# A change to a kernel

A Trainium2 kernel in raw Bass. Each change is traced through the code before it is run; then its result is given, and at the end why.

## The reference

~~~python
import numpy as np
import jax
import jax.numpy as jnp
def _softmax(x, axis=-1):
    return jax.nn.softmax(x, axis=axis)
def _gelu(x):
    return jax.nn.gelu(x, approximate=True)
def _silu(x):
    return jax.nn.silu(x)
def _sigmoid(x):
    return jax.nn.sigmoid(x)
def _layernorm(x, axis=-1, eps=1e-05):
    m = jnp.mean(x, axis=axis, keepdims=True)
    v = jnp.var(x, axis=axis, keepdims=True)
    return (x - m) / jnp.sqrt(v + eps)
def _scatter_add(tgt, idx, src, axis=0):
    return tgt.at[idx].add(src)
def _segment_sum(src, seg, n):
    return jax.ops.segment_sum(src, seg, n)
kernel_name = 'mk_macaron_d1_jaxref_r4_0318c1'
def setup_inputs(seed: int=0):
    np.random.seed(seed)
    _w = jnp.asarray
    def _L0_attn_setup():
        import jax, jax.numpy as jnp
        import numpy as np
        NUM_HEADS = 16
        ROPE_BASE = 10000.0
        QK_GAIN_INIT = 12.0
        EPS = 1e-06
        ROPE_MASK = jnp.asarray(np.tile([1.0, 0.0], NUM_HEADS // 2), dtype=jnp.float32)
        def _rope_cos_sin(seqlen, head_dim, dtype):
            half = head_dim // 2
            inv_freq = ROPE_BASE ** (-jnp.arange(0, half, dtype=jnp.float32) / half)
            theta = jnp.arange(seqlen, dtype=jnp.float32)[:, None] * inv_freq[None, :]
            return (jnp.cos(theta).astype(dtype), jnp.sin(theta).astype(dtype))
        def _apply_rope(t, cos, sin):
            d2 = t.shape[-1] // 2
            t1, t2 = (t[..., :d2], t[..., d2:])
            c = cos[None, :, None, :]
            s = sin[None, :, None, :]
            return jnp.concatenate([t1 * c - t2 * s, t1 * s + t2 * c], axis=-1)
        def _unit_norm(t):
            return t * jax.lax.rsqrt(jnp.sum(t * t, axis=-1, keepdims=True) + EPS)
        key = jax.random.key(seed)
        k0, k1, k2 = jax.random.split(key, 3)
        B, S, Dm = (2, 512, 512)
        x = jax.random.normal(k0, (B, S, Dm), dtype=jnp.float32)
        w_qkv = jax.random.normal(k1, (Dm, 3 * Dm), dtype=jnp.float32) * Dm ** (-0.5)
        w_out = jax.random.normal(k2, (Dm, Dm), dtype=jnp.float32) * Dm ** (-0.5)
        q_gain = jnp.full((NUM_HEADS,), QK_GAIN_INIT, dtype=jnp.float32)
        return {'x': x, 'w_qkv': w_qkv, 'w_out': w_out, 'q_gain': q_gain}
    _L0_attn_in = _L0_attn_setup()
    def _L0_ffn_setup():
        import jax, jax.numpy as jnp
        import numpy as np
        DIM_IN = 512
        DIM_HIDDEN = 2048
        key = jax.random.key(seed)
        k_x, k_g, k_u, k_d = jax.random.split(key, 4)
        s_in = 1.0 / np.sqrt(DIM_IN)
        s_hid = 1.0 / np.sqrt(DIM_HIDDEN)
        x = jax.random.normal(k_x, (4, 512, DIM_IN), dtype=jnp.float32)
        w_gate = jax.random.uniform(k_g, (DIM_HIDDEN, DIM_IN), jnp.float32, -s_in, s_in)
        w_up = jax.random.uniform(k_u, (DIM_HIDDEN, DIM_IN), jnp.float32, -s_in, s_in)
        w_down = jax.random.uniform(k_d, (DIM_IN, DIM_HIDDEN), jnp.float32, -s_hid, s_hid)
        return {'x': x, 'w_gate': w_gate, 'w_up': w_up, 'w_down': w_down}
    _L0_ffn_in = _L0_ffn_setup()
    _d = {'L0_attn_x': _L0_attn_in['x'], 'L0_attn_w_qkv': _L0_attn_in['w_qkv'], 'L0_attn_w_out': _L0_attn_in['w_out'], 'L0_attn_q_gain': _L0_attn_in['q_gain'], 'L0_ffn_w_gate': _L0_ffn_in['w_gate'], 'L0_ffn_w_up': _L0_ffn_in['w_up'], 'L0_ffn_w_down': _L0_ffn_in['w_down']}
    _x0 = _d['L0_attn_x']
    _d['L0_attn_x'] = jax.random.normal(jax.random.fold_in(jax.random.key(seed), 1), (8, 512, 512), dtype=_x0.dtype)
    del _x0
    return _d
def reference(L0_attn_x, L0_attn_w_qkv, L0_attn_w_out, L0_attn_q_gain, L0_ffn_w_gate, L0_ffn_w_up, L0_ffn_w_down):
    def _L0_attn_ref(x, w_qkv, w_out, q_gain):
        import jax, jax.numpy as jnp
        import numpy as np
        NUM_HEADS = 16
        ROPE_BASE = 10000.0
        QK_GAIN_INIT = 12.0
        EPS = 1e-06
        ROPE_MASK = jnp.asarray(np.tile([1.0, 0.0], NUM_HEADS // 2), dtype=jnp.float32)
        def _rope_cos_sin(seqlen, head_dim, dtype):
            half = head_dim // 2
            inv_freq = ROPE_BASE ** (-jnp.arange(0, half, dtype=jnp.float32) / half)
            theta = jnp.arange(seqlen, dtype=jnp.float32)[:, None] * inv_freq[None, :]
            return (jnp.cos(theta).astype(dtype), jnp.sin(theta).astype(dtype))
        def _apply_rope(t, cos, sin):
            d2 = t.shape[-1] // 2
            t1, t2 = (t[..., :d2], t[..., d2:])
            c = cos[None, :, None, :]
            s = sin[None, :, None, :]
            return jnp.concatenate([t1 * c - t2 * s, t1 * s + t2 * c], axis=-1)
        def _unit_norm(t):
            return t * jax.lax.rsqrt(jnp.sum(t * t, axis=-1, keepdims=True) + EPS)
        B, S, Dm = x.shape
        H = NUM_HEADS
        D = Dm // H
        qkv = (x @ w_qkv).reshape(B, S, 3, H, D)
        q, k, v = (qkv[:, :, 0], qkv[:, :, 1], qkv[:, :, 2])
        q = _unit_norm(q)
        k = _unit_norm(k)
        cos, sin = _rope_cos_sin(S, D, x.dtype)
        m = ROPE_MASK[None, None, :, None]
        q = m * _apply_rope(q, cos, sin) + (1.0 - m) * q
        k = m * _apply_rope(k, cos, sin) + (1.0 - m) * k
        logits = jnp.einsum('bshd,bthd->bhst', q, k) * q_gain[None, :, None, None]
        causal = jnp.tril(jnp.ones((S, S), dtype=bool))
        logits = jnp.where(causal[None, None], logits, jnp.finfo(logits.dtype).min)
        attn = jax.nn.softmax(logits, axis=-1)
        y = jnp.einsum('bhst,bthd->bshd', attn, v).reshape(B, S, Dm)
        return y @ w_out
    def _L0_ffn_ref(x, w_gate, w_up, w_down):
        import jax, jax.numpy as jnp
        import numpy as np
        DIM_IN = 512
        DIM_HIDDEN = 2048
        gate = jnp.einsum('bsd,hd->bsh', x, w_gate)
        up = jnp.einsum('bsd,hd->bsh', x, w_up)
        gated = jax.nn.silu(gate) * up
        return jnp.einsum('bsh,dh->bsd', gated, w_down)
    x = L0_attn_x
    x = x + 0.5 * _L0_ffn_ref(_layernorm(x, axis=-1), L0_ffn_w_gate, L0_ffn_w_up, L0_ffn_w_down)
    x = x + _L0_attn_ref(_layernorm(x, axis=-1), L0_attn_w_qkv, L0_attn_w_out, L0_attn_q_gain)
    x = x + 0.5 * _L0_ffn_ref(_layernorm(x, axis=-1), L0_ffn_w_gate, L0_ffn_w_up, L0_ffn_w_down)
    return x
_drawn_inputs = setup_inputs
def setup_inputs(seed=0):
    import zlib
    import numpy as np
    out = dict(_drawn_inputs(seed))
    spreads = {'L0_attn_q_gain': (12.0, 0.2)}
    factors = {}
    for name, (base, spread) in spreads.items():
        noise = np.random.default_rng([zlib.crc32(name.encode()), seed]).standard_normal(out[name].shape)
        drawn = base * np.exp(spread * noise) if base else spread * noise
        out[name] = jnp.asarray(drawn.astype(out[name].dtype))
    for name, factor in factors.items():
        out[name] = (out[name] * factor).astype(out[name].dtype)
    return out
~~~

## The kernel

This version passes the check below. Parts that the changes do not touch are left out, as marked.

~~~python
import concourse.bass as bass
from concourse import mybir
from concourse.alu_op_type import AluOpType as ALU
ACT = mybir.ActivationFunctionType
AX_X = mybir.AxisListType.X
RMAX = bass.bass_isa.ReduceOp.max
F32, F16, BF16, I32 = mybir.dt.float32, mybir.dt.float16, mybir.dt.bfloat16, mybir.dt.int32
P = 128
B, S, D, H = 8, 512, 512, 16
HD = D // H
HID = 2048
KC = D // P
TT = S // P
HC = HID // P
HH = H // 2
TH = S // 2
GH = 4
ST = 3 * HD
MR = 2 * GH
VW = 2 * HD + 2
# ... lines 21 to 27 left out
def build(nc, x, w_qkv, w_out, q_gain, w_gate, w_up, w_down, rope, out):
    def sb(name, cols, dt):
        return nc.alloc_sbuf_tensor(name, [P, cols], dt)
    WG = sb("WG", 2 * KC * HID, F16)[:, :].rearrange("p (s k n) -> p s k n", s=2, k=KC)
    WU = sb("WU", 2 * KC * HID, F16)[:, :].rearrange("p (s k n) -> p s k n", s=2, k=KC)
    WD = sb("WD", 2 * HC * D, F16)[:, :].rearrange("p (s k n) -> p s k n", s=2, k=HC)
    WQ = sb("WQ", 2 * KC * 3 * D, F16)[:, :].rearrange("p (s k n) -> p s k n", s=2, k=KC)
# ... lines 35 to 41 stand in the diff
    arena = sb("arena", at, F32)
    def words(name, first=0, n=None):
        a, size = place[name]
        n = size - first if n is None else n
        assert first + n <= size
        return arena[:, a + first:a + first + n]
    def halves(name, first=0, n=None):
        return words(name, first, n).bitcast(F16)
    xa = words("xa").rearrange("p (t d) -> p t d", t=TT)
    xb = words("xb").rearrange("p (t d) -> p t d", t=TT)
    X = [xa, xb]
# ... lines 53 to 58 left out
    QT = halves("qt").rearrange("p (h n) -> p h n", h=HH)
    KT = halves("kt").rearrange("p (h n) -> p h n", h=HH)
    V = halves("v").rearrange("p (t h c) -> p t h c", t=TT, h=HH)
    P32 = words("work", 0, SW)
    PHI = halves("work", SW, SW // 2)
    PLO = halves("work", SW + SW // 2, SW // 2)
    Yf = words("work", 2 * SW, TT * P).rearrange("p (t h c) -> p t h c", t=TT, h=GH)
    qs = [words("work", D * i, D) for i in range(2)]
# ... lines 67 to 78 stand in the diff
    RAWO = WQflat[:, 0:KC * D]
    ident = sb("ident", P, F32)
    ident16 = sb("ident16", P, F16)
    identb = sb("identb", P, BF16)
# ... lines 83 to 96 stand in the diff
    gpow = sb("gpow", 3, F32)
    grec = sb("grec", 3, F32)
    gscale = sb("gscale", 3, F32)
    unscale = sb("unscale", 4, F32)
    stat = sb("stat", 6 * TT, F32)
    mv = sb("mv", 2 * TT, F32)
    var2 = sb("var2", TT, F32)
# ... lines 104 to 107 left out
    rn = sb("rn", 4 * HH, F32)
# ... lines 109 to 115 left out
    def ps16(b):
        return psum[:, b * 512:(b + 1) * 512].bitcast(F16)
    QSEG = {3: 0, 2: 512, 0: 896, 1: 1024}
    KSEG = {0: 0, 1: 512, 3: 896, 2: 1024}
    QBANKS, KBANKS = ((3,), (2, 0), (1,)), ((0,), (1, 3), (2,))
    PCOLS = (slice(0, 512), slice(512, SW))
    names = """c_in raw0 raw1 raw2 raw3 down_in qkv_in out_in c_made wscaled wsent w_tr w_hi w_lo
# ... lines 123 to 129 stand in the diff
    STEPS = 2 * HC
    FFNS = [(0, 0), (1, 0), (0, 1)] + sum(([(b, 0), (b - 1, 1)] for b in range(2, B)), []) + [(B - 1, 1)]
    steps = [(b, f, i) for b, f in FFNS for i in range(STEPS)]
    place_of_step = {step: j for j, step in enumerate(steps)}
    def ffn_units(j):
        n = len(steps)
        down = [("down", j - 2)] if j >= 2 else []
        gate, up = ([[("gate", j)], [("up", j)]] if j < n else ([], []))
# ... lines 138 to 147 left out
    def order():
        o = []
        pieces = [piece for j in range(len(steps) + 2) for piece in ffn_units(j)]
        first_piece = {}
        for n, piece in enumerate(pieces):
# ... lines 153 to 159 stand in the diff
                return
            for stage in stages:
                seen[stage] = at[0]
                o.append(stage)
                held[0] = stage[0] == "values" or held[0] and stage[0] != "y out"
# ... lines 165 to 176 left out
        def piece(light=True):
            if at[0] == len(pieces) or goal["count"] is not None:
                return
            for name, j in [stage for stage in pieces[at[0]] if stage[0] == "gate"]:
                b, f, i = steps[j]
                while i % HC == 0 and ("split", b, 2 * f, 2 * (i // HC) + 1) not in seen:
                    _, stages = side.pop(0)
# ... lines 184 to 192 stand in the diff
                    normalize(at[0] + LOAD, b + 2, 0, (2 * th, 2 * th + 1))
            if True:
                beside()
        def fill(n, light=True):
            if goal["count"] is not None:
                goal["count"] += n
                return
            now = max(at[0], goal["now"])
            goal["now"] = now + (goal["end"] - now) * n / goal["beats"]
            goal["beats"] -= n
            while at[0] < round(goal["now"]):
                piece(light)
        def bank3(*stages):
            while turned:
                piece()
            put(*stages)
# ... lines 209 to 211 left out
        def projections(b, hf):
            for t in range(TT + 1):
# ... lines 214 to 220 left out
                fill(1)
                if t == 0 and hf:
                    bank3(("y turn", b, 0, 1))
                if t < TT:
                    put(("v out", b, hf, t))
                if t == TT:
                    fill(ENDS)
# ... lines 228 to 237 stand in the diff
                fill(w, False)
                put(("row max", b, hf, h, bank))
        def heads(b, hf, w):
            for h in range(GH):
                maxima(b, hf, h, PRELUDE * w)
            put(("maxima", b, hf, 0))
            fill(1)
# ... lines 245 to 280 left out
        def out(b):
# ... lines 282 to 294 left out
            put(("out part", b, TT - 1), ("out", b, TT - 1), ("out residual", b, TT - 1))
        def attention(b):
            for hf in range(2):
                projections(b, hf)
                heads(b, hf, SCARCE if b in (0, B - 1) else 1)
            out(b)
        put(("stats", 0, 0, 0), ("stats", 0, 0, 1), ("norm", 0, 0, 0), ("turn", 0, 0, 0), ("norm", 0, 0, 1), ("split", 0, 0, 0),
# ... lines 302 to 309 stand in the diff
                put(late[at[0] // 3])
            if at[0] == first_piece[0, 0, STEPS - 8]:
                normalize(at[0], 1, 0, range(TT))
        for b in range(B):
            if b:
                normalize(at[0], b - 1, 2, (2, 3))
# ... lines 316 to 318 left out
            goal.update(now=at[0], end=end, beats=goal["count"], count=None)
            attention(b)
        while at[0] < len(pieces):
            if at[0] == first_piece[B - 1, 1, 2]:
                normalize(at[0], B - 1, 2, (2, 3))
# ... lines 324 to 330 stand in the diff
    def xn_of(b, u, t):
        return t % 2 if (b, u) in ((0, 0), (B - 1, 2)) else 0
    def tile_no(b, hf, t):
        return (2 * b + hf) * TT + t
    def head_no(b, hf, h):
        return b * H + hf * HH + h
# ... lines 337 to 340 left out
    def run(stages):
        for stage in ORDER:
            if stage[0] in stages:
                stages[stage[0]](*stage[1:])
    with nc.Block() as block:
        @block.sync
        def _(sp):
# ... lines 348 to 354 stand in the diff
                    sp.wait_ge(s["w_tr"], j - 3)
                sp.dma_start(RAW[j % 4], w.rearrange("(i p) d -> p i d", p=P)).then_inc(s[f"raw{j % 4}"], 16)
                if j >= 4:
                    t = j - 4
                    sp.dma_start(RAWD[t], w_down[t * P:(t + 1) * P, :]).then_inc(s["down_in"], 16)
            sp.dma_start(RAWQ, w_qkv.rearrange("(k p) n -> p k n", p=P)).then_inc(s["qkv_in"], 16)
            sp.dma_start(RAWO.rearrange("p (k n) -> p k n", k=KC), w_out.rearrange("(k p) n -> p k n", p=P)).then_inc(s["out_in"], 16)
            for th in range(2):
                sp.dma_start(xa[:, 2 * th:2 * th + 2, :], half_of(x[0], th)).then_inc(s[f"x_in{th}"], 16)
            sp.wait_ge(s["wd_lo"], 4)
# ... lines 365 to 377 stand in the diff
        def _(pool):
            n = [0]
            def link(ins):
                n[0] += 1
                ins.then_inc(s["pool_pro"], 1)
                pool.wait_ge(s["pool_pro"], n[0])
# ... lines 384 to 388 left out
            for m in (ident, ident16, identb):
                link(nc.gpsimd.affine_select(out=m[:, :], in_=m[:, :], compare_op=ALU.not_equal, fill=1.0,
                                             base=0, pattern=[[-1, P]], channel_multiplier=1))
            nc.gpsimd.affine_select(out=maskq[:, :], in_=maskq[:, :], compare_op=ALU.is_ge, fill=MASKED,
                                    base=0, pattern=[[-1, P]], channel_multiplier=1).then_inc(s["c_made"], 1)
            pool.wait_ge(s["gmax_in"], 1)
            nc.gpsimd.partition_all_reduce(gall[:, 0:1], gmax[:, 0:1], P, RMAX).then_inc(s["gmax_all"], 1)
            def wait(name, k):
                pool.wait_ge(s[name], k)
# ... lines 398 to 401 left out
            def qkv_out(b, hf, t):
                c = slice(16 * (t % 2), 16 * (t % 2) + 16)
                wait("ssq_ready", tile_no(b, hf, t) + 1)
                nc.gpsimd.tensor_tensor(rn[:, c], ss2[:, c], mhalf[:, :], ALU.pow).then_inc(s["r_ready"], 1)
            def rotate(b, hf, t):
                wait("qn_done", tile_no(b, hf, t) + 1)
# ... lines 408 to 416 left out
                nc.gpsimd.tensor_tensor(W[:, :, hw:HD], ev[:, :, 0:hw], table(HD + hw, hw), ALU.mult).then_inc(s["pool_chain"], 1)
                wait("pool_chain", turns[0])
                nc.gpsimd.tensor_tensor(ev, U, W, ALU.add).then_inc(s["rope_done"], 1)
            def exp(b, hf, h, m):
                k = head_no(b, hf, h)
                def zero(blocks, n):
                    return nc.gpsimd.affine_select(out=blocks, in_=blocks, compare_op=ALU.is_ge, fill=0.0, base=0,
                                                   pattern=[[0, n], [1, P]], channel_multiplier=-1)
# ... lines 425 to 427 left out
                    zero(P32[:, KSEG[3]:KSEG[3] + 2 * P].rearrange("p (a n) -> p a n", a=2), 2).then_inc(s["cut_done"], 1)
                else:
                    zero(P32[:, 0:P].unsqueeze(1), 1).then_inc(s["cut_done"], 1)
            def scales(*_):
# ... lines 432 to 446 stand in the diff
        def _(act):
            def scale_rows(j):
                act.wait_ge(s["wsent"], j + 1)
                for i in range(4):
                    c, r = 4 * j + i, RAW[j % 4][:, i, :]
                    ins = nc.scalar.activation(r, r, ACT.Copy, scale=wscale[:, c:c + 1])
                ins.then_inc(s["wscaled"], 1)
            scale_rows(0)
            for j in range(8):
# ... lines 456 to 459 left out
                for k in range(KC):
                    nc.scalar.activation(W[:, 0, k, (j % 4) * 512:(j % 4 + 1) * 512], ps((j % 2) * 4 + k), ACT.Copy).then_inc(s["w_hi"], 1)
            act.wait_ge(s["scales"], 1)
            for q in range(4):
                nc.scalar.activation(WD[:, 0, 4 * q:4 * q + 4, :], WD32[:, 2048 * q:2048 * (q + 1)].rearrange("p (k n) -> p k n", n=D),
                                     ACT.Copy, scale=gscale[:, 0:1]).then_inc(s["wd_hi"], 1)
            def wait(name, k):
                act.wait_ge(s[name], k)
            def split(b, u, t):
                wait("xt_ps", place_of_norm[b, u, t] + 1)
                if u == 0 and b > 1:
                    wait("gu_ps", place_of_step[b - 2, 1, HC * (t // 2 + 1) - 1] + 1)
                elif u == 2:
                    wait("op_ps", TT * (b + 1))
                nc.scalar.activation(XT[b % 2][:, 0, :, t * P:(t + 1) * P], ps(3).rearrange("p (k n) -> p k n", k=KC), ACT.Copy).then_inc(s["xt_hi"], 1)
            def qk_out(b, hf, t):
                i, b2 = tile_no(b, hf, t), t % 2
                wait("qk_ps", i + 1)
                if t >= 2:
                    wait("st_lo", i - 1)
                nc.scalar.activation(qn[b2], ps(0), ACT.Square, scale=unscale[:, 1:2]).then_inc(s["sq_done"], 1)
                nc.scalar.activation(qs[b2], ps(0), ACT.Copy, scale=unscale[:, 1:2]).then_inc(s["qs_done"], 1)
            def v_out(b, hf, t):
                wait("v_ps", tile_no(b, hf, t) + 1)
                nc.scalar.activation(V[:, t, :, HD:2 * HD], ps(1, 0, 256).rearrange("p (h c) -> p h c", c=HD),
                                     ACT.Copy, scale=2.0 ** -17).then_inc(s["vhi_done"], 1)
# ... lines 486 to 501 stand in the diff
            def exp(b, hf, h, m):
                k, c1, c = head_no(b, hf, h), hf * HH + h, PCOLS[m]
                wait("s2_ps", 2 * k + m + 1)
                if c1:
                    wait("plo_done", 2 * k - 1 + m)
                nc.scalar.activation(P32[:, c], ps(0, 0, SW)[:, c], ACT.Exp, bias=lnbias[:, 0:1], scale=hscale[:, c1:c1 + 1]).then_inc(s["exp_done"], 1)
            def exp_high(b, hf, h, m):
# ... lines 509 to 512 left out
                nc.scalar.activation(PHI[:, c], P32[:, c], ACT.Copy).then_inc(s["phi_done"], 1)
            def y_turn(b, hf, g):
                wait("yt_ps", group_no(b, hf, g) + 1)
                nc.scalar.activation(YT(b, hf)[:, 0, g, :], ps(3), ACT.Copy).then_inc(s["yt_hi"], 1)
# ... lines 517 to 522 left out
            def parts(j):
# ... lines 524 to 526 left out
                nc.scalar.activation(HP[j % 2][0], fH[j % 2], ACT.Copy).then_inc(s["h_hi"], 1)
            def weights(out_, k):
                if out_:
                    wait("scales", 2)
                    nc.scalar.activation(WO[:, 0], RAWO.rearrange("p (k n) -> p k n", k=KC), ACT.Copy, scale=gscale[:, 2:3]).then_inc(s["pro_hi"], 1)
# ... lines 532 to 538 stand in the diff
            V_ = nc.vector
            n = [0]
            def link(ins):
                n[0] += 1
                ins.then_inc(s["dve_pro"], 1)
                dve.wait_ge(s["dve_pro"], n[0])
            def power_of_two(out, in_):
                link(V_.tensor_scalar(out, in_, LEAST, None, ALU.max))
# ... lines 547 to 553 stand in the diff
            link(V_.tensor_tensor(g4, g0, g3, ALU.mult))
            link(V_.tensor_scalar(hscale[:, :], g2, 2.0 ** -24, None, ALU.mult))
            def w_scales(j):
                c = slice(4 * j, 4 * j + 4)
                dve.wait_ge(s[f"raw{j % 4}"], 16 * (j // 4 + 1))
                link(V_.tensor_reduce(wmax[:, c], RAW[j % 4], AX_X, ALU.max, apply_absolute_value=True))
                power_of_two(wpow[:, c], wmax[:, c])
                link(V_.reciprocal(wrec[:, c], wpow[:, c]))
                V_.tensor_scalar(wscale[:, c], wrec[:, c], 2.0 ** 13, None, ALU.mult).then_inc(s["wsent"], 1)
            w_scales(0)
            w_scales(1)
            for j in range(8):
# ... lines 566 to 568 left out
                for k in range(KC):
                    dve.wait_ge(s["w_hi"], 4 * j + k + 1)
                    c = slice((j % 4) * 512, (j % 4 + 1) * 512)
                    V_.tensor_tensor(W[:, 1, k, c], ps((j % 2) * 4 + k), W[:, 0, k, c], ALU.subtract).then_inc(s["w_lo"], 1)
# ... lines 573 to 575 left out
            for m in range(16):
                q, t = m // 4, m % 4
                dve.wait_ge(s["dn_tr"], m + 1)
                ins = V_.tensor_tensor(WD32v[:, 4 * q:4 * q + 4, t * P:(t + 1) * P], ps(m % 8).rearrange("p (k n) -> p k n", n=P),
# ... lines 580 to 583 left out
            dve.wait_ge(s["gmax_all"], 1)
# ... lines 585 to 587 left out
            V_.tensor_scalar(gscale[:, 0:1], grec[:, 0:1], 2.0 ** 13, None, ALU.mult).then_inc(s["scales"], 1)
            dve.wait_ge(s["scales"], 1)
            for q in range(4):
                dve.wait_ge(s["wd_hi"], q + 1)
                V_.scalar_tensor_tensor(out=WD[:, 1, 4 * q:4 * q + 4, :].rearrange("p k n -> p (k n)"), in0=WD32[:, 2048 * q:2048 * (q + 1)], scalar=gscale[:, 0:1],
                                        in1=WD[:, 0, 4 * q:4 * q + 4, :].rearrange("p k n -> p (k n)"), op0=ALU.mult, op1=ALU.subtract).then_inc(s["wd_lo"], 1)
            pro_link = link
            links = [0]
            def wait(name, k):
                dve.wait_ge(s[name], k)
            def chained(ins):
                links[0] += 1
                ins.then_inc(s["dve_chain"], 1)
                wait("dve_chain", links[0])
            def stats(b, u, t):
                if u:
                    wait(f"x{u}_done", TT * b + t + 1)
                else:
                    wait(f"x_in{t // 2}", 16 * (b + 1))
                chained(V_.bn_stats(stat[:, 6 * t:6 * t + 6], X[b % 2][:, t, :]))
                chained(V_.bn_aggr(mv[:, 2 * t:2 * t + 2], stat[:, 6 * t:6 * t + 6]))
                V_.tensor_scalar(var2[:, t:t + 1], mv[:, 2 * t + 1:2 * t + 2], LN_EPS, 2.0 ** -18, ALU.add, ALU.mult).then_inc(s["var_ready"], 1)
            xn_reader = [None, None]
            def norm(b, u, t):
# ... lines 612 to 616 left out
                V_.tensor_scalar(xn[i], X[b % 2][:, t, :], mv[:, 2 * t:2 * t + 1], rstd[:, t:t + 1], ALU.subtract, ALU.mult).then_inc(s["xn_done"], 1)
            def split(b, u, t):
                wait("xt_hi", place_of_norm[b, u, t] + 1)
                xt = XT[b % 2][:, :, :, t * P:(t + 1) * P]
                V_.tensor_tensor(xt[:, 1], ps(3).rearrange("p (k n) -> p k n", k=KC), xt[:, 0], ALU.subtract).then_inc(s["xt_lo"], 1)
            def gated(j):
                g, u = ps(4 + j % 2, 0, TH), ps(4 + j % 2, TH, TH)
                wait("tanh_done", j + 1)
                V_.scalar_tensor_tensor(out=fH[j % 2], in0=fH[j % 2], scalar=1.0, in1=g, op0=ALU.add, op1=ALU.mult).then_inc(s["a_done"], 1)
                wait("a_done", j + 1)
                V_.scalar_tensor_tensor(out=fH[j % 2], in0=fH[j % 2], scalar=2.0 ** -50, in1=u, op0=ALU.mult, op1=ALU.mult).then_inc(s["gated"], 1)
            def parts(j):
                wait("h_hi", j + 1)
                V_.tensor_tensor(HP[j % 2][1], fH[j % 2], HP[j % 2][0], ALU.subtract).then_inc(s["h_lo"], 1)
            def residual(j):
# ... lines 632 to 634 left out
                for t in (2 * (i // HC), 2 * (i // HC) + 1):
                    V_.scalar_tensor_tensor(out=X[b % 2][:, t, :], in0=ps(6 + t % 2), scalar=unscale[:, 0:1], in1=X[b % 2][:, t, :],
                                            op0=ALU.mult, op1=ALU.add).then_inc(s[name], 1)
            def qk_out(b, hf, t):
                c = slice(16 * (t % 2), 16 * (t % 2) + 16)
                wait("sq_done", tile_no(b, hf, t) + 1)
                chained(V_.tensor_reduce(ss[:, c], qn[t % 2].rearrange("p (h c) -> p h c", c=HD), AX_X, ALU.add))
                V_.tensor_scalar(ss2[:, c], ss[:, c], QK_EPS, 2.0 ** -24, ALU.add, ALU.mult).then_inc(s["ssq_ready"], 1)
            def v_out(b, hf, t):
                wait("vhi_done", tile_no(b, hf, t) + 1)
                V_.scalar_tensor_tensor(out=V[:, t, :, 0:HD], in0=ps(1, 0, 256).rearrange("p (h c) -> p h c", c=HD), scalar=2.0 ** -17,
                                        in1=V[:, t, :, HD:2 * HD], op0=ALU.mult, op1=ALU.subtract).then_inc(s["vlo_done"], 1)
            def unit(b, hf, t):
# ... lines 648 to 654 stand in the diff
                wait("st_hi", tile_no(b, hf, t) + 1)
# ... lines 656 to 664 stand in the diff
                wait("s1_ps", 3 * head_no(b, hf, h) + bank + 1)
                for t in QBANKS[bank]:
                    ins = V_.tensor_reduce(mnegv[:, t, h:h + 1], ps(0, QSEG[t], (t + 1) * P), AX_X, ALU.max, negate=True)
                ins.then_inc(s["smax_done"], 1)
            def maxima(b, hf, g):
                k = group_no(b, hf, g)
                wait("smax_done", 3 * GH * (k + 1))
                if k:
                    wait("mt_ps", k)
                src = mnegv[:, :, g * GH:(g + 1) * GH]
                chained(V_.tensor_scalar(mstv[:, :, :, 0], src, 2.0 ** -12, None, ALU.mult))
                V_.scalar_tensor_tensor(out=mstv[:, :, :, 1], in0=src, scalar=2.0 ** -12, in1=mstv[:, :, :, 0], op0=ALU.mult, op1=ALU.subtract).then_inc(s["mst_done"], 1)
            def max_rows(b, hf, g):
                wait("mt_copied", group_no(b, hf, g) + 1)
                V_.tensor_copy(QT[ST:ST + MR, g * GH + 1:(g + 1) * GH, :],
                               QT[ST:ST + MR, g * GH, :].unsqueeze(1).broadcast_to([MR, GH - 1, S])).then_inc(s["mrow_done"], 1)
            def exp_low(b, hf, h, m):
                k, c = head_no(b, hf, h), PCOLS[m]
                wait("phi_done", 2 * k + m + 1)
                V_.tensor_tensor(PLO[:, c], P32[:, c], PHI[:, c], ALU.subtract).then_inc(s["plo_done"], 1)
                if h == HH - 1:
                    xn_reader[1] = "s2_ps", 2 * k + 2
            def y_out(b, hf, h):
                k = head_no(b, hf, h)
                wait("pv_ps", k + 1)
                if h % GH == 0 and k:
                    wait("yt_ps", group_no(b, hf, h // GH))
# ... lines 692 to 694 left out
                V_.reciprocal(yrec[:, h % GH * TT:(h % GH + 1) * TT], yp[:, :, 2 * HD]).then_inc(s["dve_chain"], 1)
                chained(V_.tensor_copy(yv, yp[:, :, 0:HD]))
                V_.tensor_tensor(yv, yp[:, :, HD:2 * HD], yv, ALU.add).then_inc(s["y_read"], 1)
            def y_norm(b, hf, h):
                wait("y_read", head_no(b, hf, h) + 1)
                yv, rec = Yf[:, :, h % GH, :], yrec[:, h % GH * TT:(h % GH + 1) * TT]
                V_.tensor_tensor(yv, yv, rec.unsqueeze(2).broadcast_to([P, TT, HD]), ALU.mult).then_inc(s["ynorm_done"], 1)
            def y_turn(b, hf, g):
                wait("yt_hi", group_no(b, hf, g) + 1)
                V_.tensor_tensor(YT(b, hf)[:, 1, g, :], ps(3), YT(b, hf)[:, 0, g, :], ALU.subtract).then_inc(s["yt_lo"], 1)
            def out_residual(b, t):
                wait("op_ps", TT * b + t + 1)
                x_t = X[b % 2][:, t, :]
                V_.scalar_tensor_tensor(out=x_t, in0=ps(t % 3), scalar=unscale[:, 2:3], in1=x_t, op0=ALU.mult, op1=ALU.add).then_inc(s["x2_done"], 1)
# ... lines 709 to 714 left out
            def scales(*_):
                V_.tensor_reduce(gmax[:, 1:2], qmax[:, :], AX_X, ALU.max).then_inc(s["gmax_in"], 2)
                wait("gmax_all", 2)
# ... lines 718 to 721 left out
                V_.tensor_scalar(gscale[:, 1:3], grec[:, 1:3], 2.0 ** 13, None, ALU.mult).then_inc(s["scales"], 1)
                wait("scales", 2)
            def weights(out_, k):
                wait("pro_hi", 1 if out_ else k + 2)
                W, raw, c = ((WO, RAWO, 2) if out_ else (WQ[:, :, k:k + 1], RAWQ[:, k], 1))
                V_.scalar_tensor_tensor(out=W[:, 1].rearrange("p k n -> p (k n)"), in0=raw, scalar=gscale[:, c:c + 1],
# ... lines 728 to 734 stand in the diff
            T_ = nc.tensor
            def three(o, lhs, rhs, first, last):
                T_.matmul(o, lhs(0), rhs(0), start=first, stop=False)
                T_.matmul(o, lhs(0), rhs(1), start=False, stop=False)
                return T_.matmul(o, lhs(1), rhs(0), start=False, stop=last)
# ... lines 740 to 757 left out
            pe.wait_ge(s["wd_lo"], 4)
            def wait(name, k):
                pe.wait_ge(s[name], k)
            reader = {2: None, 3: None}
            scored = [None]
            def take(bank, *last):
                if reader[bank]:
                    wait(*reader[bank])
                reader[bank] = last
            def turn(b, u, t):
# ... lines 768 to 773 left out
            def half_product(j, W, at):
                b, _, i = steps[j]
                th, c = i // HC, i % HC
# ... lines 777 to 780 left out
            def gate(j):
# ... lines 782 to 784 left out
                if i % HC == 0:
                    wait("xt_lo", place_of_norm[b, 2 * f, 2 * (i // HC) + 1] + 1)
                half_product(j, WG, 0)
            def up(j):
                half_product(j, WU, TH).then_inc(s["gu_ps"], 1)
            def down(j):
                c = steps[j][2] % HC
                wait("h_lo", j + 1)
                if j and c == 0:
                    b, f, i = steps[j - 1]
                    wait(*half_done(b, f, i // HC))
# ... lines 796 to 798 left out
            def qkv(b, hf, t):
# ... lines 800 to 805 left out
                elif hf:
                    wait("phi_done", 2 * head_no(b, 1, 0))
                    reader[2] = None
                elif b:
# ... lines 810 to 816 stand in the diff
                ins.then_inc(s["qk_ps"], 1)
                for kc in range(KC):
# ... lines 819 to 843 stand in the diff
                    for t in tiles:
                        w = (t + 1) * P
                        T_.matmul(ps(0, QSEG[t], w), QT[0:ST, h, t * P:(t + 1) * P], KT[0:ST, h, 0:w], start=True, stop=False)
                        ins = T_.matmul(ps(0, QSEG[t] + t * P, P), identb[:, :], maskq[:, :], start=False, stop=True)
                    ins.then_inc(s["s1_ps"], 1)
                scored[0] = ("smax_done", head_no(b, hf, h))
            def max_rows(b, hf, g):
                k = group_no(b, hf, g)
                wait("mst_done", k + 1)
# ... lines 853 to 855 left out
                ins.then_inc(s["mt_ps"], 1)
            def scores(b, hf, h):
                k = head_no(b, hf, h)
                if h % GH == 0:
                    wait("mt_copied", k // GH + 1)
                elif h % GH == 1:
                    wait("mrow_done", k // GH + 1)
# ... lines 863 to 880 left out
            def y_turn(b, hf, g):
                k = group_no(b, hf, g)
                wait("ynorm_done", GH * (k + 1))
# ... lines 884 to 891 left out
            def out_part(b, t):
# ... lines 893 to 896 left out
                    wait("phi_done", 2 * head_no(b + 1, 0, 0))
                out_chunks(b, t, range(KC - 1))
            def out_product(b, t):
                wait("yt_lo", group_no(b + 1, 0, 0))
# ... lines 901 to 907 stand in the diff
def rope_table():
    import numpy as np
    half = HD // 2
    freq = np.float32(10000.0) ** (-np.arange(half, dtype=np.float32) / np.float32(half))
    theta = np.arange(S, dtype=np.float32)[:, None] * freq[None, :]
    c, sn = np.cos(theta), np.sin(theta)
    return np.concatenate([c, c, -sn, sn], axis=1).astype(np.float32)
def kernel(**inputs):
# ... lines 916 to 920 left out
    for name in _INS:
        a = np.ascontiguousarray(inputs[name])
        arrays[f"in_{name}"] = a
        args.append(nc.dram_tensor(f"in_{name}", a.shape, F32, kind="ExternalInput").ap())
    arrays["rope_table"] = rope_table()
    args.append(nc.dram_tensor("rope_table", (S, 64), F32, kind="ExternalInput").ap())
    args.append(nc.dram_tensor("out", (B, S, D), F32, kind="ExternalOutput").ap())
# ... lines 928 to 930 left out
~~~

## The check

Each version is built for the chip and then run in the instruction-level simulator with its race detector on. The run must end, and the outputs must be finite and agree with the reference within bounds. A version can fail by a data race, a semaphore race, a deadlock, NaN or inf, wrong values, a read of memory that it has not written, or a refusal by the build. The simulator fills memory that was never written with NaN and refuses most reads of bytes that still belong to an earlier tile.

## Change 1, to the kernel above

~~~diff
--- before.py
+++ after.py
@@ -35,7 +35,7 @@
     WO = sb("WO", 2 * KC * D, F16)[:, :].rearrange("p (s k n) -> p s k n", s=2, k=KC)
     at, place = 0, {}
     for name, words in (("xa", TT * D), ("xt", KC * S), ("ffn", 2 * TH + 2 * TH), ("xn", D), ("qt", HH * S // 2),
-                        ("kt", HH * S // 2), ("xb", TT * D), ("v", TT * HH * VW // 2), ("work", 3332),
+                        ("kt", HH * S // 2), ("xb", TT * D), ("v", TT * HH * VW // 2), ("work", 3584),
                         ("yt", S * 2), ("xt2", KC * S)):
         place[name] = (at, words)
         at += words
@@ -67,12 +67,13 @@
     qn = [words("work", 2 * D + D * i, D) for i in range(2)]
     ropeU = words("work", 4 * D, D // 2)
     ropeV = words("work", 4 * D + D // 2, D // 2)
-    STK = halves("work", 5 * D, HH * ST).rearrange("p (h c) -> p h c", h=2 * HH)
+    STK = halves("work", 5 * D, 2 * HH * P // 2).rearrange("p (h c) -> p h c", h=2 * HH)
+    QKT = arena[:, place["qt"][0]:place["qt"][0] + 2 * HH * S // 2].bitcast(F16).rearrange("p (h n) -> p h n", h=2 * HH)
     fH = [words("ffn", TH * i, TH) for i in range(2)]
     HP = [[halves("ffn", 2 * TH + TH * q + TH // 2 * i, TH // 2) for q in range(2)] for i in range(2)]
     RAW = [arena[:, 2048 * (i + 1):2048 * (i + 2)].rearrange("p (i d) -> p i d", i=4) for i in range(4)]
     WD32 = arena[:, 2048:2048 + HC * D]
-    assert place["v"][0] >= 2048 + HC * D and at - KC * 3 * D >= place["work"][0]
+    assert place["v"][0] >= 2048 + HC * D and at - KC * 3 * D >= place["work"][0] + 512
     RAWQ = arena[:, at - KC * 3 * D:at].rearrange("p (k n) -> p k n", k=KC)
     WDflat, WQflat = WD.rearrange("p s k n -> p (s k n)").bitcast(F32), WQ.rearrange("p s k n -> p (s k n)").bitcast(F32)
     RAWD = [WDflat[:, HID * i:HID * (i + 1)] for i in range(4)]
@@ -83,14 +84,13 @@
     maskq = sb("maskq", P, BF16)
     ropet = sb("ropet", TT * 64, F32)
     ropev = ropet[:, :].rearrange("p (t c) -> p t c", t=TT)
-    gain = sb("gain", 5 * H, F32)
+    gain = sb("gain", H, F32)
+    pro = words("work", 0, 512)
+    wmax, wpow, wrec, wscale = (pro[:, 32 * i:32 * i + 32] for i in range(4))
+    pgu = pro[:, 128:128 + HC]
+    gains = [pro[:, 144 + H * i:144 + H * (i + 1)] for i in range(4)] + [gain[:, :]]
     hscale = sb("hscale", H, F32)
-    wmax = sb("wmax", 32, F32)
-    wpow = sb("wpow", 32, F32)
-    wrec = sb("wrec", 32, F32)
-    wscale = sb("wscale", 32, F32)
     tscale = sb("tscale", HC, F32)
-    pgu = sb("pgu", HC, F32)
     qmax = sb("qmax", KC, F32)
     gmax = sb("gmax", 3, F32)
     gall = sb("gall", 3, F32)
@@ -123,7 +123,7 @@
         dn_tr dn_st gmax_in gmax_all scales wd_hi wd_lo sel_done pro_hi pro_lo dve_pro pool_pro
         x_in0 x_in1 stored0 stored1 x1_done x2_done out_ready var_ready rstd_ready xn_done xt_ps xt_hi xt_lo
         qk_ps v_ps qs_done sq_done vhi_done vlo_done ssq_ready r_ready qn_done rope_done
-        st_hi st_lo qt_ps kt_ps qt_ev kt_ev s1_ps smax_done mst_done mt_ps mt_copied mrow_done
+        st_hi st_lo qkt_in s1_ps smax_done mst_done mt_ps mt_copied mrow_done
         s2_ps exp_done cut_done phi_done plo_done pv_ps y_read ynorm_done yt_ps yt_hi yt_lo op_ps
         gu_ps tanh_done a_done gated h_hi h_lo down_done dve_chain pool_chain"""
     s = {n: nc.alloc_semaphore(n) for n in names.split()}
@@ -153,7 +153,7 @@
             for name, j in [stage for stage in piece if stage[0] == "gate"]:
                 first_piece[steps[j]] = n
         at, goal, seen = [0], {"count": None}, {}
-        side = []
+        side, later = [], []
         turned, held = [], [False]
         def put(*stages):
             if goal["count"] is not None:
@@ -184,9 +184,15 @@
                     put(*stages)
             put(*pieces[at[0]])
             at[0] += 1
+            if later and at[0] >= later[0][0]:
+                put(later.pop(0)[1])
             for name, j in [stage for stage in pieces[at[0] - 1] if stage[0] == "residual"]:
                 b, f, i = steps[j]
                 th = i // HC
+                if f:
+                    put(("store", b, th))
+                    if b + 2 < B:
+                        later.append((at[0] + 3, ("load", b + 2, th)))
                 if f == 0:
                     normalize(at[0] + 1, b, 1, (2 * th, 2 * th + 1))
                 elif b + 2 < B:
@@ -228,10 +234,9 @@
                 if t:
                     put(("stack", b, hf, t - 1))
                     fill(2)
-                    bank3(("stack turn", b, hf, t - 1), ("stack out", b, hf, t - 1))
                 else:
                     fill(1)
-            fill(1)
+            fill(TURN)
         def maxima(b, hf, h, w):
             put(("scores max", b, hf, h))
             for bank in range(3):
@@ -302,8 +307,8 @@
             ("turn", 0, 0, 1), ("split", 0, 0, 1))
         normalize(2, 0, 0, (2, 3))
         late = {4: ("magnitude", 0, 0), 5: ("magnitude", 0, 1), 6: ("magnitude", 0, 2), 7: ("magnitude", 0, 3), 8: ("magnitude", 1, 0),
-                10: ("scales", 0, 0), 11: ("pickers", 0, 0), 12: ("weights", 1, 0), 14: ("weights", 0, 0), 15: ("weights", 0, 1),
-                16: ("weights", 0, 2), 17: ("weights", 0, 3)}
+                10: ("scales", 0, 0), 12: ("weights", 1, 0), 14: ("weights", 0, 0), 15: ("weights", 0, 1),
+                16: ("weights", 0, 2), 17: ("weights", 0, 3), 18: ("pickers", 0, 0)}
         while ("split", 0, 1, 1) not in seen or at[0] < first_piece[1, 0, 0] - 12:
             piece()
             if at[0] % 3 == 0 and at[0] // 3 in late:
@@ -324,7 +329,7 @@
             piece()
         assert not side, side
         return o
-    LOAD, LEFT, PACE, PRELUDE, SCARCE, ENDS = 9, 3, (0, 2, 3, 4), 0.4, 0.8, 3
+    LOAD, LEFT, PACE, PRELUDE, SCARCE, ENDS, TURN = 9, 3, (0, 2, 3, 4), 0.4, 0.8, 3, 2
     ORDER = order()
     norms = [stage[1:] for stage in ORDER if stage[0] == "norm"]
     place_of_norm = {norm: k for k, norm in enumerate(norms)}
@@ -348,7 +353,7 @@
             def half_of(batch, th):
                 return batch[th * TH:(th + 1) * TH, :].rearrange("(t p) d -> p t d", p=P)
             sp.dma_start(ropev, rope.rearrange("(t p) c -> p t c", p=P)).then_inc(s["c_in"], 16)
-            sp.dma_start(gain[:, 0:H], q_gain.rearrange("(a n) -> a n", a=1).broadcast_to([P, H])).then_inc(s["c_in"], 16)
+            sp.dma_start(gains[0], q_gain.rearrange("(a n) -> a n", a=1).broadcast_to([P, H])).then_inc(s["c_in"], 16)
             for j in range(8):
                 w = (w_gate if j < 4 else w_up)[(j % 4) * 512:(j % 4 + 1) * 512, :]
                 if j >= 4:
@@ -365,13 +370,17 @@
             sp.wait_ge(s["xn_done"], TT)
             for th in range(2):
                 sp.dma_start(xb[:, 2 * th:2 * th + 2, :], half_of(x[1], th)).then_inc(s[f"x_in{th}"], 16)
-            for b in range(B):
-                for th in range(2):
-                    sp.wait_ge(s["out_ready"], TT * b + 2 * th + 2)
-                    sp.dma_start(half_of(out[b], th), X[b % 2][:, 2 * th:2 * th + 2, :]).then_inc(s[f"stored{th}"], 16)
-                    if b + 2 < B:
-                        sp.wait_ge(s[f"stored{th}"], 16 * (b + 1))
-                        sp.dma_start(X[b % 2][:, 2 * th:2 * th + 2, :], half_of(x[b + 2], th)).then_inc(s[f"x_in{th}"], 16)
+            sp.wait_ge(s["sel_done"], 1)
+            def stack(b, hf, t):
+                sp.wait_ge(s["st_lo"], tile_no(b, hf, t) + 1)
+                sp.dma_start_transpose(QKT[:, :, t * P:(t + 1) * P], STK.rearrange("p h c -> p (h c)")).then_inc(s["qkt_in"], 16)
+            def store(b, th):
+                sp.wait_ge(s["out_ready"], TT * b + 2 * th + 2)
+                sp.dma_start(half_of(out[b], th), X[b % 2][:, 2 * th:2 * th + 2, :]).then_inc(s[f"stored{th}"], 16)
+            def load(b, th):
+                sp.wait_ge(s[f"stored{th}"], 16 * (b - 1))
+                sp.dma_start(X[b % 2][:, 2 * th:2 * th + 2, :], half_of(x[b], th)).then_inc(s[f"x_in{th}"], 16)
+            run({"stack": stack, "store": store, "load": load})
             for th in range(2):
                 sp.wait_ge(s[f"stored{th}"], 16 * B)
         @block.gpsimd
@@ -432,15 +441,13 @@
                 wait("gmax_in", 3)
                 nc.gpsimd.partition_all_reduce(gall[:, 1:3], gmax[:, 1:3], P, RMAX).then_inc(s["gmax_all"], 1)
             def pickers(*_):
-                wait("wd_lo", 4)
-                wait("gmax_all", 2)
-                kr = KT[ST:ST + MR, :, :]
-                krv = kr.rearrange("p (a g) n -> p a g n", g=GH)
-                link(nc.gpsimd.memset(kr, 4096.0))
-                link(nc.gpsimd.affine_select(out=krv, in_=krv, compare_op=ALU.is_ge, fill=0.0, base=0,
-                                             pattern=[[0, 2], [-2, GH], [0, S]], channel_multiplier=1))
-                nc.gpsimd.affine_select(out=krv, in_=krv, compare_op=ALU.is_ge, fill=0.0, base=1,
-                                        pattern=[[0, 2], [2, GH], [0, S]], channel_multiplier=-1).then_inc(s["sel_done"], 1)
+                wait("pro_lo", 1 + KC)
+                pads = STK[:, HH:2 * HH, ST:P]
+                kr = pads[:, :, 0:MR].rearrange("p (a g) (r c) -> p a g r c", g=GH, c=2)
+                link(nc.gpsimd.memset(pads, 0.0))
+                for g in range(GH):
+                    ins = nc.gpsimd.memset(kr[:, :, g, g, :], 4096.0)
+                ins.then_inc(s["sel_done"], 1)
                 wait("sel_done", 1)
             run({"stats": stats, "qk out": qkv_out, "unit": rotate, "exp": exp, "scales": scales, "pickers": pickers})
         @block.scalar
@@ -486,16 +493,12 @@
             def stack(b, hf, t):
                 i = tile_no(b, hf, t)
                 wait("rope_done", i + 1)
-                if t:
-                    wait("kt_ps", i)
+                if i:
+                    wait("qkt_in", 16 * i)
                 q3 = qn[t % 2].rearrange("p (h c) -> p h c", c=HD)
                 nc.scalar.activation(STK[:, :, 0:HD], q3, ACT.Copy)
                 nc.scalar.activation(STK[:, 0:HH, HD:2 * HD], q3[:, 0:HH, :], ACT.Copy)
                 nc.scalar.activation(STK[:, HH:2 * HH, 2 * HD:ST], q3[:, HH:2 * HH, :], ACT.Copy).then_inc(s["st_hi"], 1)
-            def stack_out(b, hf, t):
-                wait("qt_ps", tile_no(b, hf, t) + 1)
-                nc.scalar.activation(QT[0:ST, :, t * P:(t + 1) * P], ps16(2)[0:ST, :].rearrange("p (h n) -> p h n", h=HH),
-                                     ACT.Copy).then_inc(s["qt_ev"], 1)
             def max_rows(b, hf, g):
                 wait("mt_ps", group_no(b, hf, g) + 1)
                 nc.scalar.activation(QT[ST:ST + MR, g * GH, :], ps16(3)[ST:ST + MR, 0:S], ACT.Copy).then_inc(s["mt_copied"], 1)
@@ -532,7 +535,7 @@
                 else:
                     wait("pro_lo", 1)
                     nc.scalar.activation(WQ[:, 0, k], RAWQ[:, k], ACT.Copy, scale=gscale[:, 1:2]).then_inc(s["pro_hi"], 1)
-            run({"split": split, "qk out": qk_out, "v out": v_out, "stack": stack, "stack out": stack_out, "max rows": max_rows,
+            run({"split": split, "qk out": qk_out, "v out": v_out, "stack": stack, "max rows": max_rows,
                  "weights": weights, "exp": exp, "exp high": exp_high, "y turn": y_turn, "gated": gated, "parts": parts})
         @block.vector
         def _(dve):
@@ -547,7 +550,7 @@
                 link(V_.tensor_scalar(out.bitcast(I32), out.bitcast(I32), EXP_BITS, None, ALU.bitwise_and))
             link(V_.memset(lnbias[:, :], 14 * LN2))
             dve.wait_ge(s["c_in"], 32)
-            g0, g1, g2, g3, g4 = (gain[:, i * H:(i + 1) * H] for i in range(5))
+            g0, g1, g2, g3, g4 = gains
             link(V_.tensor_scalar(g1.bitcast(I32), g0.bitcast(I32), 0x7FFFFFFF, None, ALU.bitwise_and))
             power_of_two(g2, g1)
             link(V_.reciprocal(g3, g2))
@@ -648,7 +651,7 @@
                 i, b2 = tile_no(b, hf, t), t % 2
                 wait("r_ready", i + 1)
                 wait("qs_done", i + 1)
-                chained(V_.tensor_tensor(rn[:, 16 * b2:16 * b2 + HH], rn[:, 16 * b2:16 * b2 + HH], gain[:, 4 * H + hf * HH:4 * H + (hf + 1) * HH], ALU.mult))
+                chained(V_.tensor_tensor(rn[:, 16 * b2:16 * b2 + HH], rn[:, 16 * b2:16 * b2 + HH], gain[:, hf * HH:(hf + 1) * HH], ALU.mult))
                 V_.tensor_tensor(qn[b2].rearrange("p (h c) -> p h c", c=HD), qs[b2].rearrange("p (h c) -> p h c", c=HD),
                                  rn[:, 16 * b2:16 * b2 + 16].unsqueeze(2).broadcast_to([P, 2 * HH, HD]), ALU.mult).then_inc(s["qn_done"], 1)
             def stack(b, hf, t):
@@ -656,9 +659,6 @@
                 q3 = qn[t % 2].rearrange("p (h c) -> p h c", c=HD)
                 V_.tensor_tensor(STK[:, 0:HH, 2 * HD:ST], q3[:, 0:HH, :], STK[:, 0:HH, 0:HD], ALU.subtract)
                 V_.tensor_tensor(STK[:, HH:2 * HH, HD:2 * HD], q3[:, HH:2 * HH, :], STK[:, HH:2 * HH, 0:HD], ALU.subtract).then_inc(s["st_lo"], 1)
-            def stack_out(b, hf, t):
-                wait("kt_ps", tile_no(b, hf, t) + 1)
-                V_.tensor_copy(KT[0:ST, :, t * P:(t + 1) * P], ps16(3)[0:ST, :].rearrange("p (h n) -> p h n", h=HH)).then_inc(s["kt_ev"], 1)
             mnegv = mneg[:, :].rearrange("p (t h) -> p t h", t=TT)
             mstv = mst[:, :].rearrange("p (t h c) -> p t h c", t=TT, c=2)
             def row_max(b, hf, h, bank):
@@ -728,7 +728,7 @@
                                         in1=W[:, 0].rearrange("p k n -> p (k n)"), op0=ALU.mult, op1=ALU.subtract).then_inc(s["pro_lo"], 1)
             run({"magnitude": magnitude, "scales": scales, "weights": weights,
                  "stats": stats, "norm": norm, "split": split, "gated": gated, "parts": parts, "residual": residual,
-                 "qk out": qk_out, "v out": v_out, "unit": unit, "stack": stack, "stack out": stack_out, "row max": row_max,
+                 "qk out": qk_out, "v out": v_out, "unit": unit, "stack": stack, "row max": row_max,
                  "maxima": maxima, "max rows copy": max_rows, "exp low": exp_low, "y norm": y_norm, "y out": y_out, "y turn": y_turn, "out residual": out_residual})
         @block.tensor
         def _(pe):
@@ -810,7 +810,6 @@
                     wait("x2_done", TT * b)
                 if i == 0:
                     wait("pro_lo", 1 + KC)
-                    wait("sel_done", 1)
                 for kc in range(KC):
                     ins = three(ps(0).rearrange("p (a n) -> p a n", a=2), lambda q: XT[b % 2][:, q, kc, t * P:(t + 1) * P],
                                 lambda q: WQ[:, q, kc, 0:2 * D].rearrange("p (a n) -> p a n", a=2)[:, :, hf * 256:(hf + 1) * 256], kc == 0, kc == KC - 1)
@@ -819,25 +818,13 @@
                     ins = three(ps(1, 0, 256), lambda q: XT[b % 2][:, q, kc, t * P:(t + 1) * P],
                                 lambda q: WQ[:, q, kc, 2 * D + hf * 256:2 * D + (hf + 1) * 256], kc == 0, kc == KC - 1)
                 ins.then_inc(s["v_ps"], 1)
-            def stack_turn(b, hf, t):
-                i = tile_no(b, hf, t)
-                wait("st_lo", i + 1)
-                take(2, "qt_ev", i + 1)
-                for h in range(HH):
-                    ins = T_.transpose(ps16(2)[0:ST, h * P:(h + 1) * P], STK[:, h, :], ident16[:, :])
-                ins.then_inc(s["qt_ps"], 1)
-                take(3, "kt_ev", i + 1)
-                for h in range(HH):
-                    ins = T_.transpose(ps16(3)[0:ST, h * P:(h + 1) * P], STK[:, HH + h, :], ident16[:, :])
-                ins.then_inc(s["kt_ps"], 1)
             def bank_free(bank):
                 if scored[0]:
                     name, k = scored[0]
                     wait(name, 3 * k + bank + 1 if name == "smax_done" else 2 * k + min(bank, 1) + 1)
             def scores_max(b, hf, h):
                 if h == 0:
-                    wait("qt_ev", tile_no(b, hf, TT))
-                    wait("kt_ev", tile_no(b, hf, TT))
+                    wait("qkt_in", 16 * tile_no(b, hf, TT))
                     scored[0] = None
                 for bank, tiles in enumerate(QBANKS):
                     bank_free(bank)
@@ -901,7 +888,7 @@
                 out_chunks(b, t, [KC - 1]).then_inc(s["op_ps"], 1)
                 if t == 2:
                     reader[2] = "x2_done", TT * b + 3
-            run({"turn": turn, "gate": gate, "up": up, "down": down, "qkv": qkv, "stack turn": stack_turn, "scores max": scores_max,
+            run({"turn": turn, "gate": gate, "up": up, "down": down, "qkv": qkv, "scores max": scores_max,
                  "max rows": max_rows, "scores": scores, "values": values, "y turn": y_turn,
                  "out part": out_part, "out": out_product})
 _INS = ["L0_attn_x", "L0_attn_w_qkv", "L0_attn_w_out", "L0_attn_q_gain", "L0_ffn_w_gate", "L0_ffn_w_up", "L0_ffn_w_down"]
~~~

### Trace

1. Hunks in order.
 - `work` grows from 3332 to 3584 words. `STK` becomes 16 blocks of 128 halves. `QKT` is a joint view of `qt` and `kt`. The assert on RAWQ gains 512.
 - `wmax`, `wpow`, `wrec`, `wscale`, `pgu` and four gain vectors move into `pro`, work words 0..511. `gain` shrinks to H.
 - Semaphores `qt_ps kt_ps qt_ev kt_ev` go and `qkt_in` comes.
 - The order gains `store` and `load` stages and a `later` list, and loses `stack turn` and `stack out`. `pickers` moves from slot 11 to 18.
 - SP runs `stack` (a DMA transpose), `store` and `load` in ORDER, after `sel_done`.
 - Pool `pickers` writes pads of STK instead of KT rows.
 - ACT `stack` waits for `qkt_in`. ACT and DVE `stack_out` are gone.
 - PE `stack_turn` and the PE `sel_done` wait are gone. `scores_max` waits for `qkt_in`.

2. Layout. Offsets in words are xa 0, xt 2048, ffn 4096, xn 5120, qt 5632, kt 7680, xb 9728, v 11776 (1056 words), work 12832, yt 16416, xt2 17440, end 19488. `QKT` spans 5632..9728, exactly qt and kt, so heads 0..7 are QT and 8..15 are KT. STK is work 2560..3584, 1024 words for 2048 halves, and fits. RAWQ starts at 19488-6144 = 13344 = work+512, so the assert holds with equality. `pro` uses 4*32+16+4*16 = 208 words below that.

3. Space. The arena takes 77952 bytes. WG, WU and WD take 32768 each, WQ 24576 and WO 8192, giving 209024 against about 212992. The printed small tensors come to about 2860 bytes (ident 512, three of 256, ropet 1024, three of 64, the rest small), leaving about 1100 for the left-out ones. The change itself adds 1008 bytes and frees 256+512+64 = 832, a net of +176. The left-out tensors that can be inferred (ss, ss2, mneg, mst, mhalf, yrec and the like) need roughly 700. It appears to fit, though the total is not fully formed.

4. Does `pro` get overwritten while live? Its first later writer is ACT `qs[b2]` at work 0. That waits for `qk_ps`, and PE reaches qkv only after `wd_lo` 4, which DVE increments after its weight scaling. `g4` is used for the whole run and stays in `gain[:, :]`, which `unit` now indexes by `hf * HH`. The lines that use `pgu` are left out, but `tscale` remains a tensor of its own.

5. Picker values. `kr[:, :, g, g, :]` covers heads g and 4+g, columns 2g and 2g+1, and gets 4096. The old selects kept q with q-2g >= 0 and 1+2g-q >= 0, the same pair. After the transpose, column 96+q becomes row 96+q of KT in every tile. The pads have to outlive all 64 tiles. ACT writes only columns 0..95. Yf is work 2560..3072, which is exactly the Q heads of STK, and the K heads lie at 3072..3584. P32, PHI, PLO, qn and rope all end at or below 2560. The K pads survive.

6. Are pads ordered with the old RAWQ bytes? `wait("pro_lo", 1 + KC)` is 5: out weights once and four WQ pieces. Each DVE increment followed ACT's `pro_hi`, so both readers are finished. Slot 18 fires at piece 54. The loop also requires ("split",0,1,1), which follows the 32nd step's down product, past piece 60. The stage is therefore emitted, and after the weights of slot 17.

7. Q pads, STK[:, 0:8, 96:128], have no writer of their own. In tile 0 they hold RAWQ float words read as fp16, and after attention they hold Yf words. They are written bytes, so this is no uninitialised read, but some low halves decode as fp16 NaN. The transpose carries them to QT rows 96..127. `scores_max` reads `QT[0:ST...]`. Rows 96..103 are replaced by both `max_rows` stages before `scores`, which waits for `mt_copied` or `mrow_done`. The `scores` operands are left out; the old code wrote only rows 0..103 of QT, so an unchanged reader has no source for rows beyond 103. What remains is whether a NaN inside a copied DMA payload is itself reported.

8. Transpose operands. The dtype is 2-byte, the issuer is SP, the destination is SBUF and there are 128 partitions. The source byte offset 15392*4 = 61568 and destination 22528 + 256t are multiples of 32. The input is [128, 2048] and the output [128, 16, 128], giving out[p,h,n] = in[n,128h+p], as the heads need. The Trainium skill's DMA page asks for HWDGE, 2-byte data and a single transposing stream. SP is the only one here.

9. STK handshake. For tile 0, ACT writes, DVE raises `st_lo` to 1 and SP issues. For tile 1, ACT waits for 16. For tile 63, it waits for 1008. Tile i is issued after `st_lo` i+1, which itself needed `qkt_in` 16i, so only one transpose is ever in flight and no partial counts mix. PE waits for 16*tile_no(b,hf,4): 64, then 128, finally 1024.

10. Can the DMA overwrite QT or KT while old scores read them? `st_lo` descends from `rope_done`, `qn_done`, `r_ready`, `sq_done` and `qk_ps` of the new half. PE matmuls complete in program order, so the old scores are done. Can DVE write Yf while STK is being read? `y_out` waits for `pv_ps`, after PE's `qkt_in` wait. The reverse case, Yf still read by a y turn, is met by ACT's `yt_ps` wait in `y_turn(b,0,1)` before its next `stack`.

11. PSUM after removing `qt_ev` and `kt_ev`. For bank 0, `qkt_in` implies `qs_done` and `sq_done`. For bank 1, DVE's v out for tile 3 precedes stack 3 in its queue, so `st_lo` covers it. Bank 2 on hf=1 has `wait("phi_done", ...)`; on hf=0 with b>0, `wait("x2_done", TT * b)` covers the out product; for b=0, `wd_lo`. Bank 3 keeps its older reader in `reader[3]`, and `take` still waits on it.

12. SP order. Could `store` block a needed `stack`? It waits for a residual placed before it, and stack waits for an earlier DVE stage. `load` waits for `stored` 16*(b-1), meaning b-1 stores of that half. It is placed 3 pieces later, while stats is set at LOAD = 9, so DVE's x_in wait follows the load in ORDER. x[1] is loaded before `sel_done`, so pickers cannot starve it.

13. Weighing. No certain fault was found. The riskiest new access is the transpose into QT and KT over the previous half's data, closed by `sp.wait_ge(s["st_lo"], tile_no(b, hf, t) + 1)` through `qk_ps`. The leftover risks are NaN patterns in the Q pads being reported, builder rules for the transpose, and the thin SBUF margin. The forecast is a pass.

Verdict before the run: it passes the check (chance of passing: 77 in 100).

### Result

The version produced NaN or inf.

~~~text
NonfiniteError: arena has 492 nan elements, 0.18768310546875%
~~~

## Trying a fix

Step 7 found this fault. The message's 492 and its percentage give 262144 elements, the 128 × 16 × 128 fp16 values of `STK` that `dma_start_transpose` reads. `STK[:, 0:HH, ST:P]` needs finite values before each half's tile 0, because `Yf` overwrites it after each half.

~~~diff
--- before.py
+++ after.py
@@ -657,4 +657,6 @@
             def stack(b, hf, t):
                 wait("st_hi", tile_no(b, hf, t) + 1)
+                if t == 0:
+                    V_.memset(STK[:, 0:HH, ST:P], 0.0)
                 q3 = qn[t % 2].rearrange("p (h c) -> p h c", c=HD)
                 V_.tensor_tensor(STK[:, 0:HH, 2 * HD:ST], q3[:, 0:HH, :], STK[:, 0:HH, 0:HD], ALU.subtract)
~~~

The zeroing follows `st_hi`, which descends from the previous transpose and the last y turn, and precedes the instruction that raises `st_lo`, which SP awaits. It recurs for each half, after `Yf` has been used. No count or space changes. What remains is a second fault the NaN hid: the transpose's layout or builder rules, or a race over the reused STK, QT and KT bytes. Chance of passing: 80 in 100.

The patched version passed the check.

The run confirms that zeroing the Q pads of `STK` before each half's tile 0 removes the NaN; the patched version was not run on a chip. It adds one DVE memset per half, 16 in all. By the printed lines nothing on the chip uses the pad values that it zeroes, so the patch most likely only quiets the check; the operands of `scores` that would settle this are left out. "because `Yf` overwrites it after each half" does not hold for the first tile 0, where the pads most likely held `RAWQ` words. ACT's `stack` could fill them too, from the finite K pads (not run).

## Why change 1 failed

The rule comes from the message: NaN in float data that a DMA transpose reads stops the run. Before the change `STK` had no pads, and both `stack_out` copies took rows `[0:ST]`. A chip would likely be unharmed: `scores_max` reads `QT[0:ST...]`, `max_rows` replaces rows 96 to 103, and no printed stage of the original kernel writes QT rows 104 to 127 through `QT`. The operands of `scores` are left out.

The trace in hindsight. Step 7 reached the place and stopped short: "What remains is whether a NaN inside a copied DMA payload is itself reported." Step 13 then ranked it as a leftover risk and forecast a pass. The forecast leaned, without support, on NaN bits going unnoticed where no matmul uses them. The check asks for finite outputs and lists NaN or inf as a failure of its own.

The printed lines already gave near certainty at tile 0: the pads hold 8 × 16 × 128 = 16384 low halves of float32 weights, and random bits are an fp16 NaN with chance 1023/32768, so about 511 are expected. Step 7 wrote "some low halves" and made no count. Step 5 examined survival of the K pads only, while recording that Yf covers the Q heads; with a one-time Q-side clear in `pickers`, the tiles that follow the first `Yf` writes would still carry low halves of float32 `Yf` in this layout (not run). The patched version clears at each half's tile 0 instead.

Step 6 named a wrong step in its reason for the emission of `pickers`: `("split", 0, 1, 1)` belongs to tile 1, whose residual follows the 16th step (i = 15), not the 32nd. Whether slot 18 is reached depends on the number of pieces per step, which stands in lines left out. The patched version passed, and SP issues a transpose only after `sel_done`, so the stage did run.

To carry over. When a transfer is widened from the written columns to a whole padded block, find the writer of every pad, on every side, and after each reuse of the memory. If old float32 bytes would be read there as fp16, count the NaN patterns, since this checker reports NaN in float data that a DMA transpose reads, whether or not a later instruction would use it.
